# A change to a kernel

A Trainium2 kernel in Tile for eight cores. Each change is traced through the code before it is run; then its result is given, and at the end why.

## The inputs

From the reference program:

~~~python
kernel_name = 'mk_adj_preln_d2_adj_r2_9d2d4d'
~~~

The reference program's inputs, by name, type and shape, before any split over the cores:

~~~text
x: bfloat16 [8192, 128]
adj: bfloat16 [8192, 8192]
L0_gnn_W: bfloat16 [128, 128]
L0_gnn_b: bfloat16 [128]
L1_gnn_w_par: bfloat16 [256]
L1_gnn_b_par: bfloat16 [1]
L1_gnn_w_chi: bfloat16 [256]
L1_gnn_b_chi: bfloat16 [1]
~~~

## The kernel

This version passes the check below.

~~~python
import math
from contextlib import ExitStack
import concourse.bass as bass
from concourse import mybir
from concourse.masks import make_identity
BF = mybir.dt.bfloat16
F32 = mybir.dt.float32
I32 = mybir.dt.int32
AF = mybir.ActivationFunctionType
OP = mybir.AluOpType
ET = mybir.EngineType
GROUPS = [list(range(8))]
def input_shard_spec():
    return {}
def kernel(tc, ins, outs):
    nc = tc.nc
    adj, x = ins["adj"], ins["x"]
    out = outs[0]
    V, A, T_, G, S = nc.vector, nc.scalar, nc.tensor, nc.gpsimd, nc.sync
    with ExitStack() as top:
        ent = top.enter_context
        ent(tc.manual_schedule(engines={ET.PE, ET.Activation, ET.DVE, ET.SP}))
        cst = ent(tc.sbuf_pool(name="cst", bufs=1))
        bigp = ent(tc.sbuf_pool(name="big", bufs=1))
        dram = ent(tc.tile_pool(name="dram", bufs=1, space=bass.MemoryType.DRAM))
        pid = S.partition_id()
        AT = bigp.tile([128, 4, 32, 256], I32, name="AT")
        ATb = AT[:].bitcast(BF)
        t_dram = dram.tile([8, 128, 528], I32, name="t_dram")
        o_dram = dram.tile([8, 128, 1024], BF, name="o_dram")
        stA = ExitStack()
        natp = stA.enter_context(tc.sbuf_pool(name="nat", bufs=4))
        pa = stA.enter_context(tc.sbuf_pool(name="pa", bufs=1))
        accp = stA.enter_context(tc.psum_pool(name="acc0", bufs=1))
        psA = stA.enter_context(tc.psum_pool(name="psA", bufs=1))
        h_all = pa.tile([128, 8, 8, 128], BF, name="h_all")
        dis_all = [pa.tile([16, 128], F32, name=f"dis_all{m}") for m in range(4)]
        c = ent(
            tc.collective(
                replica_groups=GROUPS,
                shared_outs=[h_all[:]] + [d[:] for d in dis_all] + [t_dram[:], o_dram[:]],
                sems=7,
            )
        )
        nat = {}
        def load(n):
            k, pq = divmod(n, 4)
            T = nat[n] = natp.tile([128, 4096], BF, name="T")
            rows = adj[bass.ds(pid * 1024 + (pq * 256 + k * 64), 64), :]
            for p in range(4):
                S.dma_start(
                    out=T[32 * p : 32 * p + 32, :].rearrange("b (g c) -> b g c", c=256),
                    in_=rows.rearrange("(b h) (r p c) -> p b (h r) c", h=2, r=8, p=4)[p],
                )
        apid = A.partition_id()
        xb = cst.tile([128, 8, 128], BF, name="xb")
        xov = x[bass.ds(apid * 1024, 1024), :].rearrange("(p m a e) f -> p a m (e f)", p=4, m=4, a=32, e=2)
        for p in range(4):
            A.dma_start(out=xb[32 * p : 32 * p + 32].rearrange("a (m e) f -> a m (e f)", m=4), in_=xov[p])
        w_nat = cst.tile([128, 128], BF, name="w_nat")
        wsc = cst.tile([128, 4], BF, name="wsc")
        brow = cst.tile([1, 132], BF, name="brow")
        def load_weights():
            A.dma_start(out=w_nat[:], in_=ins["L0_gnn_W"][:, :])
            A.dma_start(out=wsc[:, 0:2], in_=ins["L1_gnn_w_par"][:].rearrange("(h f) -> f h", h=2))
            A.dma_start(out=wsc[:, 2:4], in_=ins["L1_gnn_w_chi"][:].rearrange("(h f) -> f h", h=2))
            A.dma_start(out=brow[:, 0:128], in_=ins["L0_gnn_b"][:].unsqueeze(0))
            A.dma_start(out=brow[:, 128:129], in_=ins["L1_gnn_b_par"][:].unsqueeze(0))
            A.dma_start(out=brow[:, 129:130], in_=ins["L1_gnn_b_chi"][:].unsqueeze(0))
        ident_f = cst.tile([128, 128], F32, name="ident_f")
        make_identity(nc, ident_f[:])
        ident_b = cst.tile([128, 128], BF, name="ident_b")
        V.tensor_copy(out=ident_b[:], in_=ident_f[:])
        sel = cst.tile([128, 32], F32, name="sel")
        V.reduce_sum(out=sel[:], in_=ident_f[:].rearrange("q (p b) -> q b p", p=4), axis=mybir.AxisListType.X)
        ones_row = cst.tile([1, 128], BF, name="ones_row")
        V.memset(ones_row[:], 1.0)
        ep5 = cst.tile([128, 1], F32, name="ep5")
        V.memset(ep5[:], 1e-5)
        x1 = cst.tile([128, 8, 128], F32, name="x1")
        wT = cst.tile([128, 128], BF, name="wT")
        bias_bc = cst.tile([128, 130], F32, name="bias_bc")
        dis_own = cst.tile([128, 8], F32, name="dis_own")
        hT = cst.tile([128, 1024], BF, name="hT")
        wrep = cst.tile([128, 2, 128], BF, name="wrep")
        t_src = cst.tile([128, 528], I32, name="t_src")
        t_own = t_src[:, 0:512].bitcast(BF).rearrange("q (t f) -> q t f", t=8)
        sr_own = t_src[:, 512:528].bitcast(F32).rearrange("q (t c) -> q t c", t=8)
        tT = cst.tile([128, 1024], BF, name="tT")
        h_own = pa.tile([128, 8, 128], BF, name="h_own")
        rs = pa.tile([128, 32], F32, name="rs")
        accs = [accp.tile([128, 512], F32, name=f"acc{h}") for h in range(2)]
        for h in range(2):
            V.memset(accs[h][:], 0.0)
        def trans(n):
            V.transpose(
                out=AT[:, n // 4, :, n % 4 * 64 : n % 4 * 64 + 64].rearrange("q m (b h) -> q h m b", h=2),
                in_=nat[n][:].bitcast(I32).rearrange("q (h m a) -> q h m a", h=2, a=32),
            )
        def rowsum(n, hh, on_dve):
            tin = nat[n][:, hh * 2048 : (hh + 1) * 2048]
            col = rs[:, 2 * n + hh : 2 * n + hh + 1]
            if on_dve:
                jv = natp.tile([128, 2048], BF, name="jv", bufs=1)
                V.tensor_scalar(out=jv[:], in0=tin, scalar1=1.0, scalar2=0.0, op0=OP.mult, op1=OP.add, accum_out=col)
            else:
                ja = natp.tile([128, 2048], BF, name="ja", bufs=1)
                A.activation(out=ja[:], in_=tin, func=AF.Copy, accum_out=col)
        def l0_mm(r, m, e, lo, hi):
            h = lo // 512
            rhs = ATb[:, :, r * 4 + m, :].rearrange("q k (i e) -> q k i e", e=2)
            if hi - lo <= 256:
                rhs = rhs[:, lo // 256, lo % 256 : lo % 256 + hi - lo, e]
            else:
                rhs = rhs[:, lo // 256 : hi // 256, :, e]
            T_.matmul(
                accs[h][:, lo - 512 * h : hi - 512 * h], lhsT=h_all[:, r, m * 2 + e, :], rhs=rhs,
                start=False, stop=False, skip_group_check=True,
            )
        prs, exs = {}, {}
        def chain_a(k, eng):
            pr = prs[k] = psA.tile([128, 2], F32, name="pr", tag="pr")
            for pq in range(4):
                T_.matmul(
                    pr[32 * pq : 32 * pq + 32, :], lhsT=sel[:], rhs=rs[:, k * 8 + pq * 2 : k * 8 + pq * 2 + 2],
                    start=True, stop=True, tile_position=(0, 32 * pq),
                )
            ex = exs[k] = pa.tile([128, 2], F32, name=f"ex{k}")
            eng.tensor_scalar_max(out=ex[:], in0=pr[:], scalar1=2.0**-63)
            A.activation(out=ex[:], in_=ex[:], func=AF.Ln)
            A.activation(out=ex[:], in_=ex[:], func=AF.Exp, scale=-0.5)
        def chain_b(k, eng):
            own = dis_own[:, 2 * k : 2 * k + 2]
            eng.scalar_tensor_tensor(out=own, in0=prs[k][:], scalar=0.0, in1=exs[k][:], op0=OP.is_gt, op1=OP.mult)
            pt2 = psA.tile([2, 128], F32, name="pt2", tag="pt2")
            T_.transpose(pt2[:], own, ident_f[:])
            drow = pa.tile([2, 128], F32, name=f"drow{k}")
            eng.tensor_copy(out=drow[:], in_=pt2[:])
            inc = c.remote_dma_broadcast_einops(
                dis_all[k][:], drow[:], remote_sem=c.sems[k], repeat="R p f -> S (R p) f"
            )
            c.wait_inc(c.sems[k], inc, acquire=[dis_all[k][:]])
        def chain_c(k):
            pd = psA.tile([128, 8, 2], F32, name="pd")
            T_.matmul(
                pd[:].rearrange("q r e -> q (r e)"), lhsT=dis_all[k][:], rhs=ident_f[0:16, 0:16], start=True, stop=True
            )
            dcol = pa.tile([128, 8, 2], F32, name="dcol", bufs=2)
            V.tensor_copy(out=dcol[:], in_=pd[:])
            for r in range(5):
                for e in range(2):
                    hv = h_all[:, r, k * 2 + e, :]
                    V.tensor_scalar_mul(out=hv, in0=hv, scalar1=dcol[:, r, e : e + 1])
            hv = h_all[:, 5:8, k * 2 : k * 2 + 2, :]
            G.tensor_tensor(
                out=hv, in0=hv, in1=dcol[:, 5:8, :].unsqueeze(3).to_broadcast([128, 3, 2, 128]), op=OP.mult
            )
        def xpart(k, lo, hi):
            for m in range(k):
                for r in range(8):
                    for e in range(2):
                        l0_mm(r, m, e, lo, hi)
        def ypart(k, rr=range(8)):
            top_ = (k + 1) * 256
            for h2 in range(k // 2 + 1):
                for r in rr:
                    for e in range(2):
                        l0_mm(r, k, e, h2 * 512, min(top_, h2 * 512 + 512))
        def ln_stats(src, pool, ts, mv, tag):
            st = pool.tile([128, len(ts), 6], F32, name=tag)
            for i, t in enumerate(ts):
                V.bn_stats(out=st[:, i, :], in_=src[:, t, :])
            for i, t in enumerate(ts):
                V.bn_aggr(out=mv[:, t, :], in_=st[:, i, :])
        def start_h():
            mv = pa.tile([128, 8, 2], F32, name="l0mv")
            ln_stats(xb, pa, range(8), mv, "l0st")
            rstd = pa.tile([128, 8], F32, name="l0rstd")
            A.activation(out=rstd[:], in_=mv[:, :, 1], func=AF.Ln, bias=ep5[:])
            A.activation(out=rstd[:], in_=rstd[:], func=AF.Exp, scale=-0.5)
            for t in range(8):
                V.tensor_scalar(
                    out=h_own[:, t, :], in0=xb[:, t, :], scalar1=mv[:, t, 0:1], scalar2=rstd[:, t : t + 1],
                    op0=OP.subtract, op1=OP.mult,
                )
            V.tensor_scalar_max(out=h_own[:], in0=h_own[:], scalar1=0.0)
            inc = c.remote_dma_broadcast_einops(
                h_all[:].rearrange("p r t f -> p r (t f)"), h_own[:].rearrange("p t f -> p (t f)"),
                remote_sem=c.sems[4], repeat="R p f -> S p R f",
            )
            c.wait_inc(c.sems[4], inc, acquire=[h_all[:]])
        def prep_weights():
            p0 = psA.tile([128, 128], BF, name="p0", tag="pr")
            T_.transpose(p0[:], w_nat[:], ident_b[:])
            V.tensor_copy(out=wT[:], in_=p0[:])
            p1 = psA.tile([128, 130], F32, name="p1", tag="pt2")
            T_.matmul(p1[:], lhsT=ones_row[:], rhs=brow[:, 0:130], start=True, stop=True)
            V.tensor_copy(out=bias_bc[:], in_=p1[:])
            for c2 in range(2):
                V.tensor_copy(out=wrep[:, c2, :], in_=wsc[:, 2 * c2 : 2 * c2 + 1].to_broadcast([128, 128]))
            for t in range(8):
                G.tensor_tensor(out=x1[:, t, :], in0=xb[:, t, :], in1=bias_bc[:, 0:128], op=OP.add)
        A.preload_act_table_set("natural_log_exp_and_others")
        start_h()
        for n in range(16):
            k, i = divmod(n, 4)
            load(n)
            if n == 15:
                rowsum(n, 0, False)
                rowsum(n, 1, True)
                trans(n)
            else:
                trans(n)
                rowsum(n, 0, False)
                rowsum(n, 1, n % 2 == 1)
            if n == 3:
                load_weights()
            if n == 6:
                prep_weights()
            if i == 3:
                chain_a(k, V)
                chain_b(k, V)
            if i == 0 and k > 0:
                xpart(k - 1, (k - 1) * 256, k * 256)
            if i == 1 and k > 0:
                chain_c(k - 1)
                if k < 3:
                    ypart(k - 1)
                else:
                    xpart(3, 768, 896)
                    ypart(2, range(0, 5))
        ypart(2, range(5, 8))
        xpart(3, 896, 1024)
        chain_c(3)
        ypart(3)
        A.copy(out=hT[:, 0:512], in_=accs[0][:])
        V.tensor_copy(out=hT[:, 512:1024], in_=accs[1][:])
        stA.close()
        with (
            tc.sbuf_pool(name="pb", bufs=1) as pb,
            tc.psum_pool(name="psB", bufs=1) as psB,
        ):
            pz = [psB.tile([128, 4, 128], F32, name=f"pz{h}") for h in range(2)]
            hTv = hT[:].rearrange("f (m q e) -> f m e q", m=4, e=2)
            mv = pb.tile([128, 8, 2], F32, name="l1mv")
            u = pb.tile([128, 8, 128], F32, name="u")
            sq = pb.tile([128, 8, 128], F32, name="sq")
            ss = pb.tile([128, 8], F32, name="ss")
            for h in range(2):
                ts = range(4 * h, 4 * h + 4)
                for t in ts:
                    T_.matmul(pz[h][:, t % 4, :], lhsT=hTv[:, t // 2, t % 2, :], rhs=wT[:], start=True, stop=True)
                for t in ts:
                    V.scalar_tensor_tensor(
                        out=x1[:, t, :], in0=pz[h][:, t % 4, :], scalar=dis_own[:, t : t + 1], in1=x1[:, t, :],
                        op0=OP.mult, op1=OP.add,
                    )
                ln_stats(x1, pb, ts, mv, f"l1st{h}")
                for t in ts:
                    V.tensor_scalar(
                        out=u[:, t, :], in0=x1[:, t, :], scalar1=mv[:, t, 0:1], scalar2=0.0,
                        op0=OP.subtract, op1=OP.max,
                    )
                    A.activation(out=sq[:, t, :], in_=u[:, t, :], func=AF.Square, accum_out=ss[:, t : t + 1])
            def small(name, n=8):
                return pb.tile([128, n], F32, name=name)
            lnv, lns, rstd, d, nrm, rn, xc, co = (
                small(s) for s in ("lnv", "lns", "rstd1", "dd", "nrm", "rn", "xc", "co")
            )
            u12, l12, d12 = (small(s, 16) for s in ("u12", "l12", "d12"))
            A.activation(out=lnv[:], in_=mv[:, :, 1], func=AF.Ln, bias=ep5[:])
            A.activation(out=rstd[:], in_=lnv[:], func=AF.Exp, scale=-0.5)
            V.tensor_scalar_max(out=ss[:], in0=ss[:], scalar1=2.0**-63)
            A.activation(out=lns[:], in_=ss[:], func=AF.Ln)
            V.tensor_tensor(out=d[:], in0=lns[:], in1=lnv[:], op=OP.subtract)
            V.tensor_scalar_max(out=d[:], in0=d[:], scalar1=2.0 * math.log(1e-15))
            A.activation(out=nrm[:], in_=d[:], func=AF.Exp, scale=0.5)
            A.activation(out=rn[:], in_=d[:], func=AF.Exp, scale=-0.5)
            V.tensor_scalar_min(out=xc[:], in0=nrm[:], scalar1=1.0 - 1e-7)
            V.tensor_scalar_add(out=u12[:, 0:8], in0=xc[:], scalar1=1.0)
            V.tensor_scalar(out=u12[:, 8:16], in0=xc[:], scalar1=-1.0, scalar2=1.0, op0=OP.mult, op1=OP.add)
            A.activation(out=l12[:], in_=u12[:], func=AF.Ln)
            A.preload_act_table_set("sigmoid_and_others")
            V.tensor_scalar(out=d12[:, 0:8], in0=u12[:, 0:8], scalar1=-1.0, scalar2=1e-30, op0=OP.add, op1=OP.max)
            V.tensor_scalar(out=d12[:, 8:16], in0=u12[:, 8:16], scalar1=-1.0, scalar2=-1e-30, op0=OP.add, op1=OP.min)
            V.reciprocal(out=d12[:], in_=d12[:])
            V.tensor_tensor(out=rn[:], in0=rn[:], in1=rstd[:], op=OP.mult)
            V.tensor_tensor(out=rn[:], in0=rn[:], in1=xc[:], op=OP.mult)
            V.tensor_tensor(out=l12[:], in0=l12[:], in1=d12[:], op=OP.mult)
            V.tensor_tensor(out=co[:], in0=l12[:, 0:8], in1=l12[:, 8:16], op=OP.add)
            V.tensor_scalar(out=co[:], in0=co[:], scalar1=0.5, scalar2=1.0, op0=OP.mult, op1=OP.max)
            V.tensor_tensor(out=co[:], in0=co[:], in1=rn[:], op=OP.mult)
            for t in range(8):
                V.tensor_scalar_mul(out=t_own[:, t, :], in0=u[:, t, :], scalar1=co[:, t : t + 1])
            pt = psB.tile([128, 1024], BF, name="pt")
            ptv = pt[:].rearrange("f (t q) -> f t q", t=8)
            for t in range(8):
                T_.transpose(ptv[:, t, :], t_own[:, t, :], ident_b[:])
            V.tensor_copy(out=tT[:, 0:512], in_=pt[:, 0:512])
            A.copy(out=tT[:, 512:1024], in_=pt[:, 512:1024])
            psr = psB.tile([128, 8, 2], F32, name="psr")
            for t in range(8):
                T_.matmul(psr[:, t, :], lhsT=tT[:, t * 128 : (t + 1) * 128], rhs=wsc[:, 1:4:2], start=True, stop=True)
            for c2 in range(2):
                V.tensor_scalar(
                    out=sr_own[:, :, c2], in0=psr[:, :, c2], scalar1=bias_bc[:, 128 + c2 : 129 + c2], scalar2=None,
                    op0=OP.add,
                )
        inc = c.remote_dma_broadcast_einops(t_dram[:], t_src[:], remote_sem=c.sems[5], repeat="R p f -> S R p f")
        c.wait_inc(c.sems[5], inc, acquire=[t_dram[:]])
        with (
            tc.sbuf_pool(name="pc", bufs=2) as pc,
            tc.psum_pool(name="psC", bufs=1) as psC,
        ):
            a_par = psC.tile([128, 1024], F32, name="a_par")
            a_chi = psC.tile([128, 1024], F32, name="a_chi")
            tpos = tT[:].rearrange("f (m e q) -> f m q e", m=4, e=2)
            trow = tT[:].rearrange("f (m e p a) -> f p m a e", m=4, e=2, p=4)
            for m in range(4):
                T_.matmul(
                    a_par[:, m * 256 : (m + 1) * 256], lhsT=wrep[:, 0, :], rhs=tpos[:, m], start=True, stop=True
                )
            for p in range(4):
                T_.matmul(
                    a_chi[:, p * 256 : (p + 1) * 256], lhsT=wrep[:, 1, :], rhs=trow[:, p], start=True, stop=True
                )
            sup = [psC.tile([128, 512], F32, name=f"sup{h}") for h in range(2)]
            pidv = V.partition_id()
            tls = {}
            def load_t(s):
                tl = tls[s] = pc.tile([128, 528], I32, name="tl", bufs=3)
                S.dma_start(out=tl[:], in_=t_dram[bass.ds((pid + s) % 8, 1)].squeeze(0))
            for s in range(8):
                rk = (pid + s) % 8
                if s == 0:
                    ts_, srs = t_own, sr_own
                else:
                    tl = tls[s]
                    ts_ = tl[:, 0:512].bitcast(BF).rearrange("q (t f) -> q t f", t=8)
                    srs = tl[:, 512:528].bitcast(F32).rearrange("q (t c) -> q t c", t=8)
                rv = ((pidv + s) % 8) * 4
                for m in range(4):
                    Bt = pc.tile([128, 2, 1024], BF, name="Bt", bufs=6)
                    bsrc = adj[bass.ds(rk * 1024, 1024), bass.ds(pid * 1024, 1024)].rearrange(
                        "(p m a e) c -> m p a e c", p=4, m=4, a=32, e=2
                    )[m]
                    for p in range(4):
                        S.dma_start(out=Bt[32 * p : 32 * p + 32], in_=bsrc[p])
                    if m == 3 and s < 7:
                        load_t(s + 1)
                    Sp = pc.tile([128, 1024, 2], BF, name="Sp", bufs=3)
                    Sc = pc.tile([128, 2, 1024], BF, name="Sc", bufs=3)
                    for e in range(2):
                        A.activation(out=Sp[:, :, e], in_=a_par[:], func=AF.Sigmoid, bias=srs[:, m * 2 + e, 0:1])
                    for e in range(2):
                        A.activation(out=Sc[:, e, :], in_=a_chi[:], func=AF.Sigmoid, bias=srs[:, m * 2 + e, 1:2])
                    spv = Sp[:].rearrange("q (k i) e -> q k (i e)", k=4)
                    V.tensor_tensor(
                        out=spv, in0=spv, in1=ATb[:, :, bass.ds(rv + m, 1), :].squeeze(2), op=OP.mult
                    )
                    V.tensor_tensor(out=Sc[:], in0=Sc[:], in1=Bt[:], op=OP.mult)
                    for e in range(2):
                        first = s == 0 and m == 0 and e == 0
                        last = s == 7 and m == 3 and e == 1
                        scv = Sc[:, e, :].rearrange("q (p k w) -> q k p w", p=4, k=4)
                        for h in range(2):
                            T_.matmul(
                                sup[h][:], lhsT=ts_[:, m * 2 + e, :], rhs=Sp[:, h * 512 : (h + 1) * 512, e],
                                start=first, stop=False,
                            )
                        for h in range(2):
                            T_.matmul(
                                sup[h][:], lhsT=ts_[:, m * 2 + e, :], rhs=scv[:, 2 * h : 2 * h + 2],
                                start=False, stop=last,
                            )
            supT = pc.tile([128, 1024], F32, name="supT", bufs=1)
            V.tensor_copy(out=supT[:, 0:512], in_=sup[0][:])
            A.copy(out=supT[:, 512:1024], in_=sup[1][:])
            pdp, psD = pc, psC
            pn = [psD.tile([128, 4, 128], F32, name=f"pn{h}") for h in range(2)]
            sv = supT[:].rearrange("f (m q e) -> f m e q", m=4, e=2)
            ssq = pdp.tile([128, 8], F32, name="ssq", bufs=1)
            sqj = pdp.tile([128, 128], F32, name="sqj", bufs=2)
            for t in range(8):
                T_.transpose(pn[t // 4][:, t % 4, :], sv[:, t // 2, t % 2, :], ident_f[:])
            for t in range(8):
                A.activation(
                    out=sqj[:], in_=pn[t // 4][:, t % 4, :], func=AF.Square, accum_out=ssq[:, t : t + 1]
                )
            nrm = pdp.tile([128, 8], F32, name="nrm2", bufs=1)
            th = pdp.tile([128, 8], F32, name="th2", bufs=1)
            A.activation(out=nrm[:], in_=ssq[:], func=AF.Sqrt)
            V.tensor_scalar_max(out=nrm[:], in0=nrm[:], scalar1=1e-15)
            A.activation(out=th[:], in_=nrm[:], func=AF.Tanh)
            V.reciprocal(out=nrm[:], in_=nrm[:])
            V.tensor_scalar_min(out=th[:], in0=th[:], scalar1=1.0 - 1e-5)
            V.tensor_tensor(out=th[:], in0=th[:], in1=nrm[:], op=OP.mult)
            ob = pdp.tile([128, 8, 128], BF, name="ob", bufs=1)
            for t in range(8):
                V.scalar_tensor_tensor(
                    out=ob[:, t, :], in0=pn[t // 4][:, t % 4, :], scalar=th[:, t : t + 1], in1=x1[:, t, :],
                    op0=OP.mult, op1=OP.add,
                )
            inc = c.remote_dma_broadcast_einops(
                o_dram[:], ob[:].rearrange("q t f -> q (t f)"), remote_sem=c.sems[6], repeat="R p f -> S R p f"
            )
            c.wait_inc(c.sems[6], inc, acquire=[o_dram[:]])
            ov = out[:, :].rearrange("(rp m a e) f -> m rp a (e f)", rp=32, m=4, a=32, e=2)
            iv = o_dram[:].rearrange("r (p a) (m g) -> m (r p) a g", p=4, m=4)
            for m in range(4):
                eng = S if m % 2 == 0 else A
                eng.dma_start(out=ov[m], in_=iv[m])
~~~

## The check

Each version is built for the chip and then run in the instruction-level simulator with its race detector on. The run must end, and the outputs must be finite and agree with the reference within bounds. A version can fail by a data race, a semaphore race, a deadlock, NaN or inf, wrong values, a read of memory that it has not written, or a refusal by the build. The simulator fills memory that was never written with NaN and refuses most reads of bytes that still belong to an earlier tile. Tile gives a tile its slot at its first write; tiles of one tag take their slots in the order in which the code first writes them, while other ready work may be reordered; a deadlock over slots is found when the kernel is built.

## Change 1, to the kernel above

~~~diff
--- before.py
+++ after.py
@@ -75,6 +75,8 @@
         V.reduce_sum(out=sel[:], in_=ident_f[:].rearrange("q (p b) -> q b p", p=4), axis=mybir.AxisListType.X)
         ones_row = cst.tile([1, 128], BF, name="ones_row")
         V.memset(ones_row[:], 1.0)
+        ones_b = cst.tile([128, 1], BF, name="ones_b")
+        V.memset(ones_b[:], 1.0)
         ep5 = cst.tile([128, 1], F32, name="ep5")
         V.memset(ep5[:], 1e-5)
         x1 = cst.tile([128, 8, 128], F32, name="x1")
@@ -118,11 +120,24 @@
                 start=False, stop=False, skip_group_check=True,
             )
         prs, exs = {}, {}
+        def pe_rowsum(k):
+            prs[k] = psA.tile([128, 2], F32, name="pr", tag="pr")
+            for rm in range(32):
+                col = ATb[:, k, rm, :].rearrange("q (w h e) -> q w h e", h=2, e=2)
+                for e in range(2):
+                    T_.matmul(
+                        prs[k][0:96, 1:2], lhsT=col[:, 0:96, 1, e], rhs=ones_b[:],
+                        start=(rm + e == 0), stop=(rm + e == 32),
+                    )
         def chain_a(k, eng):
-            pr = prs[k] = psA.tile([128, 2], F32, name="pr", tag="pr")
+            if k == 3:
+                prs[k] = psA.tile([128, 2], F32, name="pr", tag="pr")
+            pr = prs[k]
             for pq in range(4):
+                w = 1 if (k < 3 and pq < 3) else 2
                 T_.matmul(
-                    pr[32 * pq : 32 * pq + 32, :], lhsT=sel[:], rhs=rs[:, k * 8 + pq * 2 : k * 8 + pq * 2 + 2],
+                    pr[32 * pq : 32 * pq + 32, 0:w], lhsT=sel[:],
+                    rhs=rs[:, k * 8 + pq * 2 : k * 8 + pq * 2 + w],
                     start=True, stop=True, tile_position=(0, 32 * pq),
                 )
             ex = exs[k] = pa.tile([128, 2], F32, name=f"ex{k}")
@@ -147,13 +162,14 @@
             )
             dcol = pa.tile([128, 8, 2], F32, name="dcol", bufs=2)
             V.tensor_copy(out=dcol[:], in_=pd[:])
-            for r in range(5):
+            nv = 5 if k == 3 else 3
+            for r in range(nv):
                 for e in range(2):
                     hv = h_all[:, r, k * 2 + e, :]
                     V.tensor_scalar_mul(out=hv, in0=hv, scalar1=dcol[:, r, e : e + 1])
-            hv = h_all[:, 5:8, k * 2 : k * 2 + 2, :]
+            hv = h_all[:, nv:8, k * 2 : k * 2 + 2, :]
             G.tensor_tensor(
-                out=hv, in0=hv, in1=dcol[:, 5:8, :].unsqueeze(3).to_broadcast([128, 3, 2, 128]), op=OP.mult
+                out=hv, in0=hv, in1=dcol[:, nv:8, :].unsqueeze(3).to_broadcast([128, 8 - nv, 2, 128]), op=OP.mult
             )
         def xpart(k, lo, hi):
             for m in range(k):
@@ -212,7 +228,12 @@
             else:
                 trans(n)
                 rowsum(n, 0, False)
-                rowsum(n, 1, n % 2 == 1)
+                if i == 3:
+                    rowsum(n, 1, True)
+                elif k == 3:
+                    rowsum(n, 1, i == 2)
+                elif i == 2:
+                    pe_rowsum(k)
             if n == 3:
                 load_weights()
             if n == 6:
@@ -246,8 +267,12 @@
             u = pb.tile([128, 8, 128], F32, name="u")
             sq = pb.tile([128, 8, 128], F32, name="sq")
             ss = pb.tile([128, 8], F32, name="ss")
+            pt = psB.tile([128, 1024], BF, name="pt")
+            ptv = pt[:].rearrange("f (t q) -> f t q", t=8)
+            psr = psB.tile([128, 8, 2], F32, name="psr")
             for h in range(2):
                 ts = range(4 * h, 4 * h + 4)
+                hs = slice(4 * h, 4 * h + 4)
                 for t in ts:
                     T_.matmul(pz[h][:, t % 4, :], lhsT=hTv[:, t // 2, t % 2, :], rhs=wT[:], start=True, stop=True)
                 for t in ts:
@@ -262,50 +287,52 @@
                         op0=OP.subtract, op1=OP.max,
                     )
                     A.activation(out=sq[:, t, :], in_=u[:, t, :], func=AF.Square, accum_out=ss[:, t : t + 1])
-            def small(name, n=8):
-                return pb.tile([128, n], F32, name=name)
-            lnv, lns, rstd, d, nrm, rn, xc, co = (
-                small(s) for s in ("lnv", "lns", "rstd1", "dd", "nrm", "rn", "xc", "co")
-            )
-            u12, l12, d12 = (small(s, 16) for s in ("u12", "l12", "d12"))
-            A.activation(out=lnv[:], in_=mv[:, :, 1], func=AF.Ln, bias=ep5[:])
-            A.activation(out=rstd[:], in_=lnv[:], func=AF.Exp, scale=-0.5)
-            V.tensor_scalar_max(out=ss[:], in0=ss[:], scalar1=2.0**-63)
-            A.activation(out=lns[:], in_=ss[:], func=AF.Ln)
-            V.tensor_tensor(out=d[:], in0=lns[:], in1=lnv[:], op=OP.subtract)
-            V.tensor_scalar_max(out=d[:], in0=d[:], scalar1=2.0 * math.log(1e-15))
-            A.activation(out=nrm[:], in_=d[:], func=AF.Exp, scale=0.5)
-            A.activation(out=rn[:], in_=d[:], func=AF.Exp, scale=-0.5)
-            V.tensor_scalar_min(out=xc[:], in0=nrm[:], scalar1=1.0 - 1e-7)
-            V.tensor_scalar_add(out=u12[:, 0:8], in0=xc[:], scalar1=1.0)
-            V.tensor_scalar(out=u12[:, 8:16], in0=xc[:], scalar1=-1.0, scalar2=1.0, op0=OP.mult, op1=OP.add)
-            A.activation(out=l12[:], in_=u12[:], func=AF.Ln)
-            A.preload_act_table_set("sigmoid_and_others")
-            V.tensor_scalar(out=d12[:, 0:8], in0=u12[:, 0:8], scalar1=-1.0, scalar2=1e-30, op0=OP.add, op1=OP.max)
-            V.tensor_scalar(out=d12[:, 8:16], in0=u12[:, 8:16], scalar1=-1.0, scalar2=-1e-30, op0=OP.add, op1=OP.min)
-            V.reciprocal(out=d12[:], in_=d12[:])
-            V.tensor_tensor(out=rn[:], in0=rn[:], in1=rstd[:], op=OP.mult)
-            V.tensor_tensor(out=rn[:], in0=rn[:], in1=xc[:], op=OP.mult)
-            V.tensor_tensor(out=l12[:], in0=l12[:], in1=d12[:], op=OP.mult)
-            V.tensor_tensor(out=co[:], in0=l12[:, 0:8], in1=l12[:, 8:16], op=OP.add)
-            V.tensor_scalar(out=co[:], in0=co[:], scalar1=0.5, scalar2=1.0, op0=OP.mult, op1=OP.max)
-            V.tensor_tensor(out=co[:], in0=co[:], in1=rn[:], op=OP.mult)
-            for t in range(8):
-                V.tensor_scalar_mul(out=t_own[:, t, :], in0=u[:, t, :], scalar1=co[:, t : t + 1])
-            pt = psB.tile([128, 1024], BF, name="pt")
-            ptv = pt[:].rearrange("f (t q) -> f t q", t=8)
-            for t in range(8):
-                T_.transpose(ptv[:, t, :], t_own[:, t, :], ident_b[:])
-            V.tensor_copy(out=tT[:, 0:512], in_=pt[:, 0:512])
-            A.copy(out=tT[:, 512:1024], in_=pt[:, 512:1024])
-            psr = psB.tile([128, 8, 2], F32, name="psr")
-            for t in range(8):
-                T_.matmul(psr[:, t, :], lhsT=tT[:, t * 128 : (t + 1) * 128], rhs=wsc[:, 1:4:2], start=True, stop=True)
-            for c2 in range(2):
-                V.tensor_scalar(
-                    out=sr_own[:, :, c2], in0=psr[:, :, c2], scalar1=bias_bc[:, 128 + c2 : 129 + c2], scalar2=None,
-                    op0=OP.add,
-                )
+                def small(name, n=4):
+                    return pb.tile([128, n], F32, name=f"{name}{h}")
+                lnv, lns, rstd, d, nrm, rn, xc, co = (
+                    small(s) for s in ("lnv", "lns", "rstd", "dd", "nrm", "rn", "xc", "co")
+                )
+                u12, l12, d12 = (small(s, 8) for s in ("u12", "l12", "d12"))
+                A.activation(out=lnv[:], in_=mv[:, hs, 1], func=AF.Ln, bias=ep5[:])
+                A.activation(out=rstd[:], in_=lnv[:], func=AF.Exp, scale=-0.5)
+                V.tensor_scalar_max(out=ss[:, hs], in0=ss[:, hs], scalar1=2.0**-63)
+                A.activation(out=lns[:], in_=ss[:, hs], func=AF.Ln)
+                V.tensor_tensor(out=d[:], in0=lns[:], in1=lnv[:], op=OP.subtract)
+                V.tensor_scalar_max(out=d[:], in0=d[:], scalar1=2.0 * math.log(1e-15))
+                A.activation(out=nrm[:], in_=d[:], func=AF.Exp, scale=0.5)
+                A.activation(out=rn[:], in_=d[:], func=AF.Exp, scale=-0.5)
+                V.tensor_scalar_min(out=xc[:], in0=nrm[:], scalar1=1.0 - 1e-7)
+                V.tensor_scalar_add(out=u12[:, 0:4], in0=xc[:], scalar1=1.0)
+                V.tensor_scalar(out=u12[:, 4:8], in0=xc[:], scalar1=-1.0, scalar2=1.0, op0=OP.mult, op1=OP.add)
+                A.activation(out=l12[:], in_=u12[:], func=AF.Ln)
+                if h == 1:
+                    A.preload_act_table_set("sigmoid_and_others")
+                V.tensor_scalar(out=d12[:, 0:4], in0=u12[:, 0:4], scalar1=-1.0, scalar2=1e-30, op0=OP.add, op1=OP.max)
+                V.tensor_scalar(out=d12[:, 4:8], in0=u12[:, 4:8], scalar1=-1.0, scalar2=-1e-30, op0=OP.add, op1=OP.min)
+                V.reciprocal(out=d12[:], in_=d12[:])
+                V.tensor_tensor(out=rn[:], in0=rn[:], in1=rstd[:], op=OP.mult)
+                V.tensor_tensor(out=rn[:], in0=rn[:], in1=xc[:], op=OP.mult)
+                V.tensor_tensor(out=l12[:], in0=l12[:], in1=d12[:], op=OP.mult)
+                V.tensor_tensor(out=co[:], in0=l12[:, 0:4], in1=l12[:, 4:8], op=OP.add)
+                V.tensor_scalar(out=co[:], in0=co[:], scalar1=0.5, scalar2=1.0, op0=OP.mult, op1=OP.max)
+                V.tensor_tensor(out=co[:], in0=co[:], in1=rn[:], op=OP.mult)
+                for t in ts:
+                    if h == 1 and t % 2 == 0:
+                        A.activation(out=t_own[:, t, :], in_=u[:, t, :], func=AF.Copy, scale=co[:, t % 4 : t % 4 + 1])
+                    else:
+                        V.tensor_scalar_mul(out=t_own[:, t, :], in0=u[:, t, :], scalar1=co[:, t % 4 : t % 4 + 1])
+                for t in ts:
+                    T_.transpose(ptv[:, t, :], t_own[:, t, :], ident_b[:])
+                V.tensor_copy(out=tT[:, h * 512 : h * 512 + 512], in_=pt[:, h * 512 : h * 512 + 512])
+                for t in ts:
+                    T_.matmul(
+                        psr[:, t, :], lhsT=tT[:, t * 128 : (t + 1) * 128], rhs=wsc[:, 1:4:2], start=True, stop=True
+                    )
+                for c2 in range(2):
+                    V.tensor_scalar(
+                        out=sr_own[:, hs, c2], in0=psr[:, hs, c2], scalar1=bias_bc[:, 128 + c2 : 129 + c2],
+                        scalar2=None, op0=OP.add,
+                    )
         inc = c.remote_dma_broadcast_einops(t_dram[:], t_src[:], remote_sem=c.sems[5], repeat="R p f -> S R p f")
         c.wait_inc(c.sems[5], inc, acquire=[t_dram[:]])
         with (
~~~

### Trace

1. The hunks, in the diff's order.
 - (a) New `ones_b` [128,1] BF in `cst`, memset by V.
 - (b) New `pe_rowsum(k)`: takes `prs[k]` from `psA` under `tag="pr"` and issues 64 matmuls from `ATb` into column 1, partitions 0 to 95.
 - (c) `chain_a` allocates `pr` only for k == 3 and narrows the `sel` matmuls to width `w`.
 - (d) `chain_c` splits r between V and G at `nv` = 3 or 5.
 - (e) The main loop chooses among `rowsum(n, 1, ...)`, nothing, and `pe_rowsum(k)`.
 - (f) The psB section: `pt`, `psr` are created earlier, `hs` is added, and the coefficient chain runs per half h on 4- and 8-wide tiles, with some of `t_own` written on ScalarE.

2. `ones_b`: `V.memset(ones_b[:], 1.0)` stands before the main loop and writes all 128 rows; the only reader is `rhs=ones_b[:]`. Both are under Tile's dependency tracking. Closed.

3. Does `pe_rowsum` sum the right numbers? `AT` is [128,4,32,256] I32, so `ATb[:, k, rm, :]` is [128,512] BF, and `(w h e)` with h=2, e=2 gives w=128. `trans` writes position pq*64 + 2b + h of the 256, from the view `q m (b h) -> q h m b`. Hence w = 32*pq + b, with h the half. Partition 32p+a, `rm` and e together cover the 4096 columns of one row. Output partition w, column 1 is therefore the sum for row (pq, b, h=1). The former path gave `sel`-summed `rs[:, 2n+1]` at `pr[32*pq+b, 1]`, where hh=1 is BF columns 2048 to 4095, which is I32 half h=1. They agree.

4. Are the flags right? `start=(rm + e == 0)` holds only for rm=0, e=0. `stop=(rm + e == 32)` holds only for rm=31, e=1, the 64th matmul; rm=15 has neither. M = 96 touches quadrants 0 to 2 of one bank.

5. Does `chain_a` destroy column 1? Its matmuls have `start=True` on `pr[32*pq:32*pq+32, 0:1]` for pq 0, 1, 2. The PSUM page of the Trainium skill says such a matmul clears the written-bits of the bank in its quadrants, not the data, and nothing accumulates into column 1 afterwards. Column 1 keeps its sums. For pq=3, w=2 writes both columns of partitions 96 to 127, so `chain_b` and the `eng.tensor_scalar_max` read a full [128,2].

6. Is an unwritten `rs` column read? For k<3, pq<3 the odd column is never written, and w=1 reads only column 2n. For n=3, 7, 11, `rowsum(n, 1, True)` fills it and w=2 reads it. For k=3: n=12, 13 go to A, n=14 to V, n=15 through its own branch; w=2 for all four. `pe_rowsum(k)` runs at n=4k+2 after `trans(n)`, so pq 0, 1, 2 are in `AT`, exactly the 96 columns used. No gap.

7. Who holds the slot of tag "pr", with `psA` at bufs=1? Formerly each `pr` was first written in `chain_a` at n=4k+3 and last read in `chain_b` directly after, so the slot was free in between. Now `prs[k]` is first written at n=4k+2 and last read by `in0=prs[k][:]` at n=4k+3. One other user exists: `p0 = psA.tile([128, 128], BF, name="p0", tag="pr")` in `prep_weights`. When does that run? `if n == 6: prep_weights()`.

8. The loop by hand around it.
 - n=2 (k=0, i=2): `pe_rowsum(0)` takes slot pr. n=3: `load_weights()`, then `chain_a(0)`, `chain_b(0)`; the slot is released after the `scalar_tensor_tensor`.
 - n=6 (k=1, i=2): `trans(6)`, `rowsum(6, 0, False)`, `pe_rowsum(1)`: the first of its 64 matmuls gives `prs[1]` the slot. Then, in the same trip, `prep_weights()`: `T_.transpose(p0[:], w_nat[:], ident_b[:])` is the first write of `p0`, same tag, one slot.
 - n=7: `chain_a(1)` issues the `sel` matmuls into `prs[1]`, then the max; `chain_b(1)` reads `prs[1]` for the last time.

9. Can `p0` get the slot? It needs the release of `prs[1]`, which depends on all its accessors, including the four `sel` matmuls and two V reads of n=7. Can those run ahead of the `p0` transpose? `ent(tc.manual_schedule(engines={ET.PE, ET.Activation, ET.DVE, ET.SP}))` names PE, so PE keeps code order: the transpose of `p0` stands before the `sel` matmuls. The transpose waits for the release, the release waits for matmuls behind it on the same queue. Both `prs[1]` and `p0` are live under one slot; no second buffer exists. That is a cycle with no timing in it.

10. Would p1 or pd have the same trouble? `p1` uses "pt2"; `pt2` of k=0 is finished at n=3 and that of k=1 starts at n=7. `pd` has its own name. At n=10 and n=14 no other "pr" user appears. Only n=6 collides.

11. `chain_c`: nv=3 gives G the slice `3:8`, a [128,5,2,128] shape matching `8 - nv`; r 0 to 2 on V. All eight r are scaled once, and G's operands are SBUF. Closed.

12. The psB section. `small` names carry h, so none of these tiles is shared between halves. `hs` equals `ts`; `co[:, t % 4 : ...]` indexes 0 to 3. `u12` splits at 4, as does `l12`. ScalarE's `Copy` with a [128,1] scale writes SBUF; copy is filler in every table set by the ScalarE page. The sigmoid preload follows the last Ln, in h=1. `tT` half h is copied before the `psr` matmuls read its columns t*128, within the half. Each `psr` matmul stands alone, so the bank's bit clearing costs nothing; same-bank accesses of PE and V to `pt` are serialised by Tile. No fault here.

13. Weighing: the arithmetic of the new row sums and of the split halves holds. The slot cycle at n=6 is met on every schedule and before any simulation, since slot deadlocks are found when the kernel is built. The forecast is a deadlock: `p0` waits for the slot of `prs[1]`, whose remaining matmuls stand behind `p0` on PE.

Verdict before the run: it deadlocks (chance of passing: 4 in 100).

### Result

The version deadlocked.

~~~text
concourse.bass_interp.DeadlockException: Deadlock detected!
Tile p0_437 (needed by I-438, InstMatmult from kernel.py::210) is waiting for a slot of tag 'pr' of pool 'psA' (bufs=1); all of that tag's slots are held by pr_372.
Tile T_610 (needed by I-611, InstDMACopy from kernel.py::51) is waiting for a slot of tag 'T' (without tag= or offset=, a tile's tag is its name) of pool 'nat' (bufs=4); all of that tag's slots are held by T_453, T_478, T_502, T_537.
If the tiles on a line above must be live at the same time, raise bufs= for their tag or give some of them another tag.
Core 0, ins I-439, InstTensorCopy from kernel.py::211 deadlocked waiting for instruction I-438, InstMatmult from kernel.py::210 to complete in instruction I-439
Core 0, ins I-441, InstMatmult from kernel.py::213 deadlocked waiting for instruction I-438, InstMatmult from kernel.py::210 to start in instruction I-441
Core 0, ins I-442, InstTensorCopy from kernel.py::214 deadlocked waiting for instruction I-441, InstMatmult from kernel.py::213 to complete in instruction I-442
Core 0, ins I-442, InstTensorCopy from kernel.py::214 deadlocked waiting for instruction I-439, InstTensorCopy from kernel.py::211 to start in instruction I-442
Core 0, ins I-443, InstTensorCopy from kernel.py::216 deadlocked waiting for instruction I-442, InstTensorCopy from kernel.py::214 to start in instruction I-443
Core 0, ins I-444, InstTensorCopy from kernel.py::216 deadlocked waiting for instruction I-443, InstTensorCopy from kernel.py::216 to start in instruction I-444
Core 0, ins I-445, InstTensorTensor from kernel.py::218 deadlocked waiting for instruction I-442, InstTensorCopy from kernel.py::214 to complete in instruction I-445
Core 0, ins I-446, InstTensorTensor from kernel.py::218 deadlocked waiting for instruction I-442, InstTensorCopy from kernel.py::214 to complete in instruction I-446
Core 0, ins I-448, InstTensorTensor from kernel.py::218 deadlocked waiting for instruction I
~~~

## Trying a fix

Steps 7 to 9 found this fault: `p0_437` is the tile of `prep_weights` at n=6, `pr_372` is `prs[1]` from `pe_rowsum(1)`, and I-438 is the `p0` transpose. The waiting `T_610` follows from the stall. A separate tag for `p0` removes the shared slot.

~~~diff
--- before.py
+++ after.py
@@ -207,5 +207,5 @@
             c.wait_inc(c.sems[4], inc, acquire=[h_all[:]])
         def prep_weights():
-            p0 = psA.tile([128, 128], BF, name="p0", tag="pr")
+            p0 = psA.tile([128, 128], BF, name="p0", tag="p0")
             T_.transpose(p0[:], w_nat[:], ident_b[:])
             V.tensor_copy(out=wT[:], in_=p0[:])
~~~

With its own tag `p0` needs no release of `prs[1]`, so PE passes the transpose and reaches the `sel` matmuls of n=7. PSUM then holds two `acc` banks and four in `psA` (`pr`, `pt2`, `pd`, `p0`), six of eight. The other users of `pr` follow one another without overlap. The remaining risk lies in parts that never ran: the 96-column matmuls into column 1, and the split halves; both traced clean. Chance of passing: 90 in 100.

The patched version passed the check.

The run confirms the cause and the patch: with `tag="p0"` the build finishes and the outputs agree with the reference; the patched version was not run on a chip. The patch cures the fault. It keeps the whole change, adds no order and gives up one more PSUM bank. The six banks counted in the forecast fit. The reworked row sums, the `chain_c` split and the half-by-half section passed together, so no hunk is proven alone.

## Why change 1 failed

A slot goes to a tile at its first write and comes back only after all accessors of that tile have finished; this is Tile's release rule. Under a single slot, an accessor of the tile that holds the slot must not stand behind the next tile's first write on an engine that keeps code order.

Before the change each `prs[k]` began and ended in the trip n = 4k+3, so the slot was free when `prep_weights()` ran.

On a chip. The build stops while the instructions are being ordered, so no program exists and nothing reaches a chip.

The trace in hindsight. The forecast was right. Step 9 decided it, after steps 7 and 8 placed `prs[1]` and `p0` on one slot in trip n = 6.

Step 3 is false in one number: "cover the 4096 columns of one row". The view `(r p c)` with r=8, p=4, c=256 makes a row 8192 BF columns, and 128 partitions × 32 `rm` × 2 `e` is 8192. Its conclusion that the two sums agree still holds: the `sel` path adds 4 × 2048 = 8192 as well. Step 7's "first written at n=4k+2" holds only for k < 3: `prs[3]` is still first written in `chain_a`, at n = 15, which does not touch the collision at n = 6.

The patched version keeps the `pe_rowsum`, `chain_c` and per-half code, which settles the doubts of steps 3 to 6, 11 and 12 as far as the check goes. The trace named no second fault, and the run showed none.

To carry over. When a change lengthens the span from a tile's first write to its last use, list every other tile under the same tag and check that, on engines kept in code order, no more of them are live at one time than `bufs` gives slots. With `bufs=1`, none may be first written inside that span on an engine kept in code order while an accessor of the tile that holds the slot stands behind that write on that engine.
